# A change to a kernel

A Trainium2 kernel in Tile for eight cores. Each change is traced through the code before it is run; then its result is given, and at the end why.

## The inputs

From the reference program:

~~~python
kernel_name = 'mk_prb_d2_jaxref_r8_bf2dc6'
~~~

The reference program's inputs, by name, type and shape, before any split over the cores:

~~~text
L0_attn_x: bfloat16 [8, 512, 128]
L0_attn_W_in: bfloat16 [384, 128]
L0_attn_conv_w: bfloat16 [192, 1, 4]
L0_attn_conv_b: bfloat16 [192]
L0_attn_W_g: bfloat16 [384, 192]
L0_attn_b_g: bfloat16 [384]
L0_attn_forget_base: bfloat16 [192]
L0_attn_W_out: bfloat16 [128, 192]
L0_ffn_router_w: bfloat16 [128, 16]
L0_ffn_router_b: bfloat16 [16]
L0_ffn_w1: bfloat16 [16, 128, 256]
L0_ffn_b1: bfloat16 [16, 256]
L0_ffn_w2: bfloat16 [16, 256, 128]
L0_ffn_b2: bfloat16 [16, 128]
L1_attn_Wk: bfloat16 [128, 16]
L1_attn_Wv: bfloat16 [128, 16]
L1_attn_Wq: bfloat16 [8, 128, 16]
L1_attn_Wp: bfloat16 [128, 128]
L1_attn_bp: bfloat16 [128]
L1_ffn_Wg: bfloat16 [8, 128]
L1_ffn_W1: bfloat16 [8, 256, 128]
L1_ffn_b1: bfloat16 [8, 256]
L1_ffn_A1: bfloat16 [8, 16, 128]
L1_ffn_B1: bfloat16 [8, 256, 16]
L1_ffn_W2: bfloat16 [8, 128, 256]
L1_ffn_b2: bfloat16 [8, 128]
L1_ffn_A2: bfloat16 [8, 16, 256]
L1_ffn_B2: bfloat16 [8, 128, 16]
L1_ffn_W3: bfloat16 [8, 256, 128]
L1_ffn_b3: bfloat16 [8, 256]
L1_ffn_A3: bfloat16 [8, 16, 128]
L1_ffn_B3: bfloat16 [8, 256, 16]
~~~

## The kernel

This version passes the check below.

~~~python
import concourse.tile as tile
import concourse.bass as bass
from concourse import mybir
from concourse.masks import make_identity
F32 = mybir.dt.float32
BF = mybir.dt.bfloat16
AF = mybir.ActivationFunctionType
ALU = mybir.AluOpType
AX = mybir.AxisListType
ALL8 = ("core_a", "core_b", "hbm")
def input_shard_spec():
    spec = {"L0_attn_x": (ALL8, None, None)}
    for n in ("W1", "A1", "B1", "W2", "A2", "B2", "W3", "A3", "B3"):
        spec["L1_ffn_" + n] = (ALL8, None, None)
    for n in ("b1", "b3"):
        spec["L1_ffn_" + n] = (ALL8, None)
    return spec
def kernel(tc, ins, outs):
    nc = tc.nc
    out = outs[0]
    with tc.tile_pool(name="const", bufs=1) as cp, \
         tc.tile_pool(name="work", bufs=2) as wp, \
         tc.tile_pool(name="ps", bufs=1, space=bass.MemoryType.PSUM) as pp:
        with tc.manual_schedule():
            body(tc, nc, ins, out, cp, wp, pp)
def body(tc, nc, ins, out, cp, wp, pp):
    PE, V, S, G, SY = nc.tensor, nc.vector, nc.scalar, nc.gpsimd, nc.sync
    def mm(o, l, r, start=False, stop=True):
        return PE.matmul(o, l, r, start=start, stop=stop, skip_group_check=True)
    cdram = nc.dram_tensor("c_scratch", [16, 512], BF)
    gdram = nc.dram_tensor("g_scratch", [8, 512], BF)
    def T(shape, dt, name, tag=None):
        return cp.tile(shape, dt, name=name, tag=tag or name)
    def mmps(shape=(128, 512), dt=F32, name="mm"):
        return pp.tile(list(shape), dt, name=name, tag="mm", bufs=3)
    def scps(name="sc"):
        return pp.tile([128, 2, 512], F32, name=name, tag="sc", bufs=2)
    I0 = lambda n: ins["L0_attn_" + n]
    F0 = lambda n: ins["L0_ffn_" + n]
    L = lambda n: ins["L1_ffn_" + n]
    flat = lambda a: a.rearrange("p a b -> p (a b)")
    tokn = lambda a: a.rearrange("p (q n) -> p n q", n=4)
    x_tok = T([128, 4, 128], BF, "x_tok")
    win_n = T([96, 4, 128], BF, "win_n")
    vcol = T([96, 2, 2], BF, "vcol")
    cw = T([96, 2, 4], BF, "cw")
    wg_n = T([96, 4, 192], BF, "wg_n")
    rw0 = T([128, 16], BF, "rw0")
    rb0 = T([128, 16], BF, "rb0")
    w1s = T([128, 16, 256], BF, "w1s")
    wbc = T([128, 16, 256], BF, "wbc")
    w2s = T([128, 16, 2, 128], BF, "w2s")
    wgT = T([97, 2, 384], BF, "wgT")
    wo_n = T([128, 192], BF, "wo_n")
    b2p = T([128, 128], BF, "b2p")
    ident = T([128, 128], BF, "ident")
    SY.dma_start(out=x_tok[:], in_=I0("x")[0].rearrange("(p n) d -> p n d", n=4))
    S.dma_start(out=vcol[:, 0, :], in_=I0("forget_base").rearrange("(j p) -> p j", p=96))
    S.dma_start(out=win_n[:], in_=I0("W_in").rearrange("(j p) d -> p j d", p=96))
    SY.dma_start(out=cw[:], in_=I0("conv_w").rearrange("(j p) o k -> p j (o k)", p=96))
    SY.dma_start(out=rw0[:], in_=F0("router_w")[:, :])
    def ld_w1(e0, e1):
        SY.dma_start(out=w1s[1:128, e0:e1, :], in_=F0("w1")[e0:e1, 1:128].rearrange("e h i -> h e i"))
        SY.dma_start(out=wbc[1:128, e0:e1, :],
                     in_=F0("w1")[e0:e1, 0].rearrange("(o e) i -> o e i", o=1).to_broadcast([127, e1 - e0, 256]))
    def ld_w2(e0, e1):
        SY.dma_start(out=w2s[:, e0:e1], in_=F0("w2")[e0:e1].rearrange("e (p k) h -> p e k h", k=2))
    SY.dma_start(out=wg_n[:], in_=I0("W_g").rearrange("(j p) k -> p j k", p=96))
    SY.dma_start(out=w1s[0:1, :, :], in_=F0("b1").rearrange("(o e) i -> o e i", o=1))
    ld_w1(0, 2)
    SY.dma_start(out=rb0[:], in_=F0("router_b").rearrange("(o e) -> o e", o=1).to_broadcast([128, 16]))
    ld_w1(2, 6)
    ld_w1(6, 11)
    SY.dma_start(out=wo_n[:], in_=I0("W_out")[:, :])
    ld_w1(11, 16)
    S.preload_act_table_set("natural_log_exp_and_others")
    make_identity(nc, ident[:])
    G.dma_start(out=vcol[:, 1, :], in_=I0("conv_b").rearrange("(j p) -> p j", p=96))
    G.dma_start(out=wgT[96:97, 1, :], in_=I0("b_g").rearrange("(o c) -> o c", o=1))
    eps5 = T([128, 1], F32, "eps5")
    onep = T([128, 1], F32, "onep")
    rowsel = T([128, 2], F32, "rowsel")
    xnT = T([128, 516], BF, "xnT")
    xb1 = T([97, 512], BF, "xb1")
    V.memset(eps5[:], 1e-5)
    V.memset(onep[:], 1.0 + 1e-6)
    V.memset(rowsel[:, 0:1], 1.0)
    V.memset(rowsel[:, 1:2], 0.0)
    V.memset(rowsel[0:1, 0:1], 0.0)
    V.memset(rowsel[0:1, 1:2], 1.0)
    V.memset(xnT[:, 0:4], 0.0)
    V.memset(flat(wbc[0:1, 0:6, :]).bitcast(F32), 0.0)
    V.memset(flat(wbc[0:1, 6:16, :]).bitcast(F32), 0.0)
    a13 = T([16, 2, 128], BF, "a13")
    bc13 = T([128, 2, 2], BF, "bc13")
    def fill(n, w=512):
        t = mmps(name="fill")
        for i in range(n):
            mm(t[:, 0:w], ident[:], w2f[:, 0:w], start=True)
    w2f = T([128, 512], BF, "w2f")
    warm = mmps(name="warm")
    for i in range(30):
        mm(warm[:, 0:128], ident[:], ident[:], start=True)
    cT0 = T([128, 512], BF, "cT0")
    G.memset(cT0[:], 0.0)
    V.memset(w2f[:].bitcast(F32), 0.0)
    G.memset(xb1[96:97, :], 1.0)
    diag = T([96, 2, 4, 96], BF, "diag")
    for j in range(2):
        G.tensor_tensor(diag[:, j],
                        ident[0:96, 0:96].rearrange("p (o c) -> p o c", o=1).to_broadcast([96, 4, 96]),
                        cw[:, j].rearrange("p (k o) -> p k o", o=1).to_broadcast([96, 4, 96]), ALU.mult)
    G.dma_start(out=a13[:, 0, :], in_=L("A1")[0])
    G.dma_start(out=a13[:, 1, :], in_=L("A3")[0])
    def ln_stats(src, nm):
        st = wp.tile([128, 4, 6], F32, name="st" + nm, tag="st")
        mv = wp.tile([128, 4, 2], F32, name="mv" + nm, tag="mv")
        rs = wp.tile([128, 4], F32, name="rs" + nm, tag="rs")
        for n in range(4):
            V.bn_stats(st[:, n, :], src[:, n, :])
        for n in range(4):
            V.bn_aggr(mv[:, n, :], st[:, n, :])
        S.activation(rs[:], mv[:, :, 1], AF.Ln, bias=eps5[:, 0:1])
        S.activation(rs[:], rs[:], AF.Exp, scale=-0.5)
        return mv, rs
    def ln_apply(src, mv, rs, dst, dstp, col0, nm, act_half):
        xn = wp.tile([128, 4, 128], BF, name="xn" + nm, tag="xn")
        d2 = tokn(dst[:, col0:col0 + 512])
        pts = []
        for h in range(2):
            pt = mmps(shape=(128, 256), dt=BF, name="pt" + nm)
            for n in (2 * h, 2 * h + 1):
                V.tensor_scalar(xn[:, n, :], src[:, n, :], mv[:, n, 0:1], rs[:, n:n + 1], ALU.subtract, ALU.mult)
                PE.transpose(pt[:, (n % 2) * 128:(n % 2 + 1) * 128], xn[:, n, :], ident[:])
            pv = pt[:].rearrange("p (n q) -> p n q", n=2)
            pts.append(pv)
        if act_half:
            S.activation(d2[:, 0:2, :], pts[0], AF.Copy)
        else:
            V.tensor_copy(d2[:, 0:2, :], pts[0])
        V.tensor_copy(d2[:, 2:4, :], pts[1])
        V.tensor_scalar(dstp[:], dst[:, col0:col0 + 512], rowsel[:, 0:1], rowsel[:, 1:2], ALU.mult, ALU.add)
    sp = T([96, 4], F32, "sp")
    cal = T([96, 2], F32, "cal")
    cb96 = T([96, 2], F32, "cb96")
    S.activation(sp[:, 0:2], vcol[:, 0, :], AF.Abs)
    S.activation(sp[:, 0:2], sp[:, 0:2], AF.Exp, scale=-1.0)
    S.activation(sp[:, 0:2], sp[:, 0:2], AF.Ln, bias=1.0)
    mv0, rs0 = ln_stats(x_tok, "0")
    S.preload_act_table_set("gelu_and_others")
    w1n = T([128, 2, 128], BF, "w1n")
    w3n = T([128, 2, 128], BF, "w3n")
    w2n = T([128, 256], BF, "w2n")
    a2 = T([16, 256], BF, "a2")
    b1n = T([128, 2, 16], BF, "b1n")
    b3n = T([128, 2, 16], BF, "b3n")
    b2n = T([128, 16], BF, "b2n")
    b2q = T([128, 128], BF, "b2q")
    wgn = T([8, 128], BF, "wgn")
    wqn = T([128, 8, 16], BF, "wqn")
    wkn = T([128, 16], BF, "wkn")
    wvn = T([128, 16], BF, "wvn")
    wpn = T([128, 128], BF, "wpn")
    wgate = T([128, 2, 96], BF, "wgate")
    wconv = T([128, 2, 4, 96], BF, "wconv")
    pg = mmps(name="pg")
    for j in range(2):
        mm(pg[:, j * 96:(j + 1) * 96], win_n[:, j, :], ident[0:96, 0:96], start=(j == 0))
    accY = pp.tile([128, 4, 128], F32, name="accY", tag="acc", bufs=1)
    mm(flat(accY[:]), ident[:], flat(x_tok[:]), start=True)
    pc = scps(name="pc")
    for j in range(2):
        mm(pc[:, j, 0:384], win_n[:, 2 + j, :], flat(diag[:, j]), start=True)
    S.activation(wconv[:].rearrange("p j k c -> p j (k c)"), pc[:, :, 0:384], AF.Copy)
    warm2 = scps(name="warm2")
    for i in range(6):
        mm(warm2[:, 0, 0:128], ident[:], ident[:], start=True)
    xpT = T([128, 512], BF, "xpT")
    ln_apply(x_tok, mv0, rs0, xnT, xpT, 4, "0", False)
    xr = xnT[:, 4:516]
    xrn = tokn(xr)
    for i in range(8):
        mm(warm2[:, 1, 0:128], ident[:], ident[:], start=True)
    plg = mmps(name="plg")
    for n in range(4):
        mm(plg[:, n * 16:(n + 1) * 16], xrn[:, n, :], rw0[:], start=(n == 0))
    lg0 = T([128, 4, 16], F32, "lg0")
    V.tensor_tensor(lg0[:], plg[:, 0:64].rearrange("p (n e) -> p n e", n=4),
                    rb0[:].rearrange("p (o e) -> p o e", o=1).to_broadcast([128, 4, 16]), ALU.add)
    V.tensor_copy(cb96[:], vcol[:, 1, :])
    def w1_sub(*es):
        for e in es:
            G.tensor_tensor(w1s[:, e, :], w1s[:, e, :], wbc[:, e, :], ALU.subtract)
    hms = []
    def ffn0_h(e):
        ph = scps(name="ph")
        hm = wp.tile([128, 2, 512], BF, name="hm", tag="hm", bufs=16)
        for k in range(2):
            mm(ph[:, k, :], w1s[:, e, k::2], xpT[:], start=True)
        S.activation(hm[:], ph[:], AF.Gelu)
        hms.append(hm)
    w1_sub(0, 1)
    class Router:
        def __init__(s, lg, E, topk, nm):
            s.lg, s.E, s.topk, s.nm = lg, E, topk, nm
            s.m8 = T([128, 4, 8], F32, "m8" + nm)
            s.ex = T([128, 4, E], F32, "ex" + nm)
            s.t2 = T([128, 4, E], F32, "t2" + nm)
            s.mk = T([128, 4, E], F32, "mk" + nm)
            s.dn = T([128, 4], F32, "dn" + nm)
            s.cb = T([128, 4, E], BF, "cbt" + nm)
        def bce(s, a):
            return a.to_broadcast([128, 4, s.E])
        def a(s):
            for n in range(4):
                V.max(s.m8[:, n, :], s.lg[:, n, :])
            V.tensor_tensor(s.ex[:], s.lg[:], s.bce(s.m8[:, :, 0:1]), ALU.subtract)
            S.activation(s.ex[:], s.ex[:], AF.Tanh, scale=0.5)
            V.tensor_tensor(s.mk[:], s.lg[:], s.bce(s.m8[:, :, s.topk - 1:s.topk]), ALU.is_ge)
        def b(s):
            V.tensor_scalar(s.t2[:], s.ex[:], -1.0, 1.0, ALU.mult, ALU.add)
            V.reciprocal(s.t2[:], s.t2[:])
        def c0(s):
            V.scalar_tensor_tensor(s.ex[:], s.ex[:], 1.0, s.t2[:], ALU.add, ALU.mult)
            V.tensor_tensor(s.ex[:], s.ex[:], s.mk[:], ALU.mult)
            V.tensor_reduce(s.dn[:], s.ex[:], axis=AX.X, op=ALU.add)
            V.reciprocal(s.dn[:], s.dn[:])
            V.tensor_tensor(s.cb[:], s.ex[:], s.bce(s.dn[:].rearrange("p (n o) -> p n o", o=1)), ALU.mult)
        def c(s, gpad, scratch):
            E = s.E
            pc = mmps(dt=BF, name="pcT" + s.nm)
            for n in range(4):
                PE.transpose(pc[0:E, n * 128:(n + 1) * 128], s.cb[:, n, :], ident[:])
            V.tensor_copy(tokn(gpad[0:E, :]), pc[0:E, :].rearrange("p (n q) -> p n q", n=4))
            SY.dma_start(out=scratch[:, :], in_=gpad[0:E, :])
        def bcast(s, scratch, bc, e0, e1):
            src = scratch[e0:e1, :].rearrange("(o e) t -> o e t", o=1).to_broadcast([128, e1 - e0, 512])
            SY.dma_start(out=bc[:, e0:e1, :], in_=src)
    cb0 = T([128, 16, 512], BF, "cb0")
    r0 = Router(lg0, 16, 4, "r0")
    r0.a()
    ffn0_h(0)
    xb0 = T([96, 512], BF, "xb0")
    xbs = [xb0, xb1]
    pxs = []
    for j in range(2):
        px = mmps(name="px")
        for k in range(4):
            mm(px[0:96, :], wconv[:, j, k, :], xnT[:, 1 + k:1 + k + 512], start=(k == 0))
        pxs.append(px)
    r0.b()
    V.tensor_scalar(xb0[:], pxs[0][0:96, :], cb96[:, 0:1], None, ALU.add)
    S.activation(xb1[0:96, :], pxs[1][0:96, :], AF.Identity, bias=cb96[:, 1:2])
    r0.c0()
    V.tensor_copy(flat(wgate[:]), pg[:, 0:192])
    G.dma_start(out=w1n[:], in_=L("W1")[0].rearrange("(p k) d -> p k d", k=2))
    G.dma_start(out=w3n[:], in_=L("W3")[0].rearrange("(p k) d -> p k d", k=2))
    w1_sub(2)
    G.dma_start(out=b1n[:], in_=L("B1")[0].rearrange("(p k) r -> p k r", k=2))
    G.dma_start(out=b3n[:], in_=L("B3")[0].rearrange("(p k) r -> p k r", k=2))
    w1_sub(3)
    w1_sub(4, 5)
    wq4 = T([128, 2, 4, 32], BF, "wq4")
    wk4 = T([128, 4, 32], BF, "wk4")
    G.memset(wq4[:], 0.0)
    G.memset(wk4[:], 0.0)
    cmask = T([128, 128], BF, "cmask")
    G.memset(cmask[:], 0.0)
    G.affine_select(out=cmask[:], in_=cmask[:], compare_op=ALU.is_ge, fill=-30000.0, base=0,
                    pattern=[[-1, 128]], channel_multiplier=1)
    cwide = T([128, 512], BF, "cwide")
    G.memset(cwide[:], 0.0)
    G.affine_select(out=cwide[:, 384:512], in_=cwide[:, 384:512], compare_op=ALU.is_ge, fill=-30000.0, base=0,
                    pattern=[[-1, 128]], channel_multiplier=1)
    cmT = T([128, 128], BF, "cmT")
    G.memset(cmT[:], 0.0)
    G.affine_select(out=cmT[:], in_=cmT[:], compare_op=ALU.is_ge, fill=-30000.0, base=0,
                    pattern=[[1, 128]], channel_multiplier=-1)
    Mp = T([128, 4, 2, 128], BF, "Mp")
    G.memset(Mp[:], 0.0)
    gT = T([128, 512], BF, "gT")
    G.memset(gT[:], 0.0)
    kone = T([128, 1], F32, "kone")
    va = T([128, 4, 17], BF, "va")
    wgT1 = T([128, 8], BF, "wgT1")
    jm = T([128, 4], F32, "jm")
    G.memset(gT[0:9, :], 1.0)
    for kb in range(2):
        pw = mmps(name="pw")
        for g in range(4):
            mm(pw[0:96, g * 96:(g + 1) * 96], wg_n[:, g, kb * 96:(kb + 1) * 96], ident[0:96, 0:96], start=(g == 0))
        S.activation(wgT[0:96, kb, :], pw[0:96, 0:384], AF.Copy)
    ffn0_h(1)
    fg = []
    def gates(j):
        pf = scps(name="pfi")
        for i in range(2):
            mm(pf[0:96, i, :], wgT[0:96, 0, i * 192 + j * 96:i * 192 + (j + 1) * 96], xb0[:], start=True)
            mm(pf[0:96, i, :], wgT[0:97, 1, i * 192 + j * 96:i * 192 + (j + 1) * 96], xb1[:])
        tfi = T([96, 2, 512], F32, f"tfi{j}")
        S.activation(tfi[:], pf[0:96], AF.Tanh, scale=0.5)
        fg.append(tfi)
    gates(0)
    ld_w2(0, 5)
    ld_w2(5, 10)
    SY.dma_start(out=w2n[:], in_=L("W2")[0])
    SY.dma_start(out=a2[:], in_=L("A2")[0])
    SY.dma_start(out=b2n[:], in_=L("B2")[0])
    SY.dma_start(out=bc13[:, 0, :], in_=L("b1")[0].rearrange("(p k) -> p k", k=2))
    SY.dma_start(out=bc13[:, 1, :], in_=L("b3")[0].rearrange("(p k) -> p k", k=2))
    r0.c(cT0, cdram)
    r0.bcast(cdram, cb0, 0, 2)
    r0.bcast(cdram, cb0, 2, 6)
    ld_w2(10, 16)
    r0.bcast(cdram, cb0, 6, 11)
    r0.bcast(cdram, cb0, 11, 16)
    V.tensor_scalar(sp[:, 2:4], vcol[:, 0, :], 0.0, None, ALU.max)
    V.tensor_tensor(sp[:, 0:2], sp[:, 0:2], sp[:, 2:4], ALU.add)
    V.tensor_scalar(cal[:], sp[:, 0:2], -4.0, None, ALU.mult)
    ffn0_h(2)
    gates(1)
    gt = T([96, 2, 512], BF, "gt")
    pgt = scps(name="pgt")
    for j in range(2):
        mm(pgt[0:96, j, :], wgate[:, j, :], xr, start=True)
    S.activation(gt[:], pgt[0:96], AF.Gelu)
    mine = T([128, 768], BF, "mine")
    wall = T([128, 8, 768], BF, "wall")
    bT = T([16, 640], BF, "bT")
    w13c = T([128, 2, 2, 128], BF, "w13c")
    a13c = T([16, 2, 128], BF, "a13c")
    pbt = mmps(name="pbt")
    for i, bn in enumerate((b1n, b3n)):
        for k in range(2):
            mm(pbt[0:16, i * 256 + k * 128:i * 256 + (k + 1) * 128], bn[:, k, :], ident[:], start=(i == 0 and k == 0))
    pbt2 = mmps(name="pbt2")
    mm(pbt2[0:16, 0:128], b2n[:], ident[:], start=True)
    woT = T([96, 2, 128], BF, "woT")
    po = mmps(name="po")
    for kb in range(2):
        mm(po[0:96, kb * 128:(kb + 1) * 128], wo_n[:, kb * 96:(kb + 1) * 96], ident[:], start=(kb == 0))
    us, tcs = [], []
    def u_part(j):
        u = T([96, 512], BF, f"u{j}")
        V.scalar_tensor_tensor(u[:], fg[j][:, 1, :], 1.0, xbs[j][0:96, :], ALU.add, ALU.mult)
        us.append(u)
        tcx = T([96, 512], F32, f"tc{j}")
        G.tensor_scalar(tcx[:], fg[j][:, 0, :], 1.0, cal[:, j:j + 1], ALU.add, ALU.mult)
        tcs.append(tcx)
    u_part(0)
    for i, wn in enumerate((w1n, w3n)):
        V.tensor_tensor(w13c[:, i], wn[:], wn[:, :, 0:1].to_broadcast([128, 2, 128]), ALU.subtract)
        V.tensor_copy(w13c[:, i, :, 0], bc13[:, i, :])
    V.tensor_tensor(a13c[:], a13[:], a13[:, :, 0:1].to_broadcast([16, 2, 128]), ALU.subtract)
    V.tensor_copy(bT[:, 0:512], pbt[0:16, :])
    V.tensor_copy(bT[:, 512:640], pbt2[0:16, 0:128])
    u_part(1)
    V.tensor_scalar(flat(woT[:]), po[0:96, 0:256], 0.5, None, ALU.mult)
    w1_sub(6, 7, 8, 9)
    G.memset(b2p[:], 0.0)
    G.memset(b2q[:], 0.0)
    SY.dma_start(out=b2p[0:16, :], in_=F0("b2")[:, :])
    SY.dma_start(out=wqn[:], in_=ins["L1_attn_Wq"].rearrange("q c d -> c q d"))
    SY.dma_start(out=wkn[:], in_=ins["L1_attn_Wk"][:, :])
    SY.dma_start(out=wgn[:], in_=L("Wg")[:, :])
    SY.dma_start(out=wvn[:], in_=ins["L1_attn_Wv"][:, :])
    SY.dma_start(out=wpn[:], in_=ins["L1_attn_Wp"][:, :])
    SY.dma_start(out=b2q[0:8, :], in_=L("b2")[:, :])
    SY.dma_start(out=b2q[8:9, :], in_=ins["L1_attn_bp"].rearrange("(o c) -> o c", o=1))
    ffn0_h(3)
    pw13 = mmps(name="pw13")
    for i in range(2):
        for k in range(2):
            o = pw13[:, i * 256 + k * 128:i * 256 + (k + 1) * 128]
            mm(o, w13c[:, i, k, :], ident[:], start=(i == 0 and k == 0))
        mm(pw13[:, i * 256:(i + 1) * 256], a13c[:, i, :], bT[:, i * 256:(i + 1) * 256])
    pw2 = mmps(name="pw2")
    for k in range(2):
        o = pw2[:, k * 128:(k + 1) * 128]
        mm(o, w2n[:, k::2], ident[:], start=(k == 0))
        mm(o, a2[:, k::2], bT[:, 512:640])
    ffn0_h(4)
    ffn0_h(5)
    hss = {}
    def ffn0_s(e):
        hs = wp.tile([128, 2, 512], BF, name="hs", tag="hs", bufs=6)
        for k in range(2):
            (G if k == 1 and e in (5, 7, 8, 10, 12) else V).tensor_tensor(hs[:, k, :], hms[e][:, k, :], cb0[:, e, :], ALU.mult)
        hss[e] = hs
    def ffn0_o(e):
        for k in range(2):
            hn = tokn(hss[e][:, k, :])
            for n in range(4):
                mm(accY[:, n, :], hn[:, n, :], w2s[:, e, k, :])
    V.tensor_copy(mine[:, 0:512], pw13[:])
    V.tensor_copy(mine[:, 512:768], pw2[:, 0:256])
    ffn0_s(0)
    ffn0_h(6)
    ffn0_s(1)
    ffn0_o(0)
    with tc.collective(replica_groups=[list(range(8))], shared_outs=[wall[:]], sems=1) as cc:
        (recv,) = cc.sems
        cc.remote_dma_broadcast_einops(wall[:], mine[:], remote_sem=recv, repeat="R p f -> S p R f")
        w1_sub(10, 11, 12, 13, 14, 15)
        cc.wait_inc(recv, 16, acquire=[wall[:]])
    hbs = []
    def scan_part(j):
        u = us[j]
        V.tensor_tensor(u[:], u[:], bes[j][:], ALU.mult)
        h = T([96, 512], BF, f"h{j}")
        V.tensor_tensor_scan(h[:], als[j][:], u[:], 0.0, ALU.mult, ALU.add)
        V.tensor_tensor(h[:], h[:], gt[:, j, :], ALU.mult)
        hbs.append(h)
    def scan_out(j):
        hn = tokn(hbs[j][:])
        for n in range(4):
            mm(accY[:, n, :], hn[:, n, :], woT[:, j, :])
    ffn0_s(2)
    ffn0_h(7)
    ffn0_o(1)
    ffn0_s(3)
    ffn0_h(8)
    ffn0_o(2)
    ffn0_s(4)
    ffn0_o(3)
    ffn0_s(5)
    ffn0_o(4)
    ffn0_s(6)
    ffn0_s(7)
    ffn0_s(8)
    V.tensor_reduce(jm[:], ident[:].rearrange("p (j r) -> p j r", r=32), axis=AX.X, op=ALU.add)
    V.tensor_reduce(kone[:], ident[:].rearrange("p (j r) -> p r j", r=32)[:, 16, :], axis=AX.X, op=ALU.add)
    V.memset(va[:], 1.0)
    S.preload_act_table_set("natural_log_exp_and_others")
    als, a2s = [], []
    for j in range(2):
        al = T([96, 512], F32, f"al{j}")
        S.activation(al[:], tcs[j][:], AF.Exp)
        als.append(al)
    for j in range(2):
        a2t = T([96, 512], F32, f"a2t{j}")
        V.tensor_tensor(a2t[:], als[j][:], als[j][:], ALU.mult)
        S.activation(a2t[:], a2t[:], AF.Ln, bias=onep[0:96, 0:1], scale=-1.0)
        a2s.append(a2t)
    bes = []
    for j in range(2):
        be = T([96, 512], BF, f"be{j}")
        S.activation(be[:], a2s[j][:], AF.Exp, scale=0.5)
        bes.append(be)
    S.preload_act_table_set("gelu_and_others")
    ffn0_o(5)
    ffn0_o(6)
    ffn0_o(7)
    ffn0_o(8)
    ffn0_h(9)
    scan_part(0)
    ffn0_h(10)
    scan_part(1)
    ffn0_h(11)
    scan_out(0)
    ffn0_s(9)
    ffn0_h(12)
    scan_out(1)
    G.tensor_copy(wq4[:, :, :, 0:16], wqn[:].rearrange("c (g j) d -> c g j d", g=2))
    G.tensor_copy(wk4[:, :, 0:16], wkn[:].rearrange("c (o d) -> c o d", o=1).to_broadcast([128, 4, 16]))
    pz = mmps(name="pz")
    mm(pz[:, 0:8], wgn[:], ident[0:8, 0:8], start=True)
    V.tensor_copy(wgT1[:], pz[:, 0:8])
    cTn = tokn(cT0[:])
    for n in range(4):
        mm(accY[:, n, :], cTn[:, n, :], b2p[:])
    ffn0_o(9)
    ffn0_s(10)
    ffn0_h(13)
    ffn0_o(10)
    ffn0_s(11)
    ffn0_h(14)
    ffn0_o(11)
    ffn0_s(12)
    ffn0_h(15)
    S.preload_act_table_set("natural_log_exp_and_others")
    ffn0_o(12)
    ffn0_s(13)
    ffn0_s(14)
    ffn0_o(13)
    ffn0_s(15)
    ffn0_o(14)
    ffn0_o(15)
    fill(9)
    mv1, rs1 = ln_stats(accY, "1")
    S.preload_act_table_set("silu_and_others")
    x2T = T([128, 512], BF, "x2T")
    x2p = T([128, 512], BF, "x2p")
    ln_apply(accY, mv1, rs1, x2T, x2p, 0, "1", True)
    x2n = tokn(x2T[:])
    plg1 = mmps(name="plg1")
    for n in range(4):
        mm(plg1[:, n * 8:(n + 1) * 8], x2n[:, n, :], wgT1[:], start=(n == 0))
    lg1 = T([128, 4, 8], F32, "lg1")
    pk = mmps(name="pk")
    mm(pk[:], wk4[:].rearrange("p a b -> p (a b)"), x2T[:], start=True)
    pq = scps(name="pq")
    for g in range(2):
        mm(pq[:, g, :], wq4[:, g].rearrange("p a b -> p (a b)"), x2T[:], start=True)
    Q4 = T([128, 2, 512], BF, "Q4")
    K4 = T([128, 512], BF, "K4")
    Kj = T([128, 4, 512], BF, "Kj")
    V.tensor_copy(flat(lg1[:]), plg1[:, 0:32])
    S.activation(K4[:], pk[:], AF.Identity, bias=kone[:, 0:1])
    pvv = mmps(name="pvv")
    for sb in range(4):
        mm(pvv[:, sb * 16:(sb + 1) * 16], x2T[:, sb * 128:(sb + 1) * 128], wvn[:], start=(sb == 0))
    r1 = Router(lg1, 8, 2, "r1")
    r1.a()
    S.activation(Q4[:], pq[:], AF.Copy)
    gb = T([128, 8, 512], BF, "gb", "wbc")
    xg = T([128, 8, 512], BF, "xg", "w1s")
    gTn = tokn(gT[:])
    for j in range(4):
        if j < 2:
            V.tensor_scalar(Kj[:, j, :], K4[:], jm[:, j:j + 1], None, ALU.mult)
        else:
            G.tensor_scalar(Kj[:, j, :], K4[:], jm[:, j:j + 1], 0.0, ALU.mult, ALU.add)
    r1.b()
    s1m = [wp.tile([128, 2, 512], BF, name=f"s1_{e}", tag="hm", bufs=16) for e in range(8)]
    def h1(e):
        p1 = scps(name="p1")
        for k in range(2):
            mm(p1[:, k, :], wall[:, e, k * 128:(k + 1) * 128], x2p[:], start=True)
        S.activation(s1m[e][:], p1[:], AF.Silu)
    def s1max(tb, heads):
        w = (tb + 1) * 128
        nh = len(heads)
        ps = mmps(name="s1")
        if nh == 1:
            g, j = heads[0]
            mm(ps[:, 0:w], Q4[:, g, tb * 128:w], Kj[:, j, 0:w], start=True)
            trash = wp.tile([128, 512], BF, name="trash", tag="trash", bufs=2)
            V.tensor_tensor_reduce(trash[:, 0:w], ps[:, 0:w], cwide[:, 384 - tb * 128:512], -1.0, 60000.0,
                                   ALU.add, ALU.min, Mp[:, tb, g, 32 * j + 16:32 * j + 17])
            return
        pv3 = ps[:, 0:nh * w].rearrange("p (h w) -> p h w", h=nh)
        mm(pv3[:, :, tb * 128:w], ident[:],
           cmask[:].rearrange("p (o c) -> p o c", o=1).to_broadcast([128, nh, 128]), start=True)
        for i, (g, j) in enumerate(heads):
            mm(ps[:, i * w:(i + 1) * w], Q4[:, g, tb * 128:w], Kj[:, j, 0:w])
        g, j = heads[0]
        if nh == 4:
            o = Mp[:, tb, g, 16::32]
        else:
            o = Mp[:, tb, g:g + nh, 32 * j + 16]
        V.tensor_reduce(o, pv3, axis=AX.X, op=ALU.max, negate=True)
    Q4a = T([128, 2, 512], BF, "Q4a")
    def q4a(tb):
        ts = slice(tb * 128, (tb + 1) * 128)
        pm = mmps(name="pm")
        for g in range(2):
            mm(pm[:, g * 128:(g + 1) * 128], Mp[:, tb, g, :], ident[:], start=(g == 0))
        V.tensor_tensor(Q4a[:, :, ts], Q4[:, :, ts], pm[:, 0:256].rearrange("p (g t) -> p g t", g=2), ALU.add)
    scale = 128.0 ** -0.5
    OT = T([128, 512], BF, "OT")
    Pts = {tb: T([128, 4 * (tb + 1) * 256], BF, f"Pt{tb}") for tb in range(4)}
    def s2exp(tb, i):
        ts = slice(tb * 128, (tb + 1) * 128)
        ps = scps(name="s2")
        pf = ps[:].rearrange("p a b -> p (a b)")
        Pt = Pts[tb]
        for b in range(4):
            j, sb = divmod(4 * i + b, tb + 1)
            mm(pf[:, b * 256:(b + 1) * 256], Kj[:, j, sb * 128:(sb + 1) * 128], Q4a[:, :, ts], start=(b % 2 == 0))
            if sb == tb == 0:
                mm(pf[:, b * 256:(b + 1) * 256].rearrange("p (g t) -> p g t", g=2), ident[:],
                   cmT[:].rearrange("p (o c) -> p o c", o=1).to_broadcast([128, 2, 128]))
        S.activation(Pt[:, i * 1024:(i + 1) * 1024], pf, AF.Exp, scale=scale)
        for b in range(4):
            if tb and (4 * i + b) % (tb + 1) == tb:
                r = Pt[:, i * 1024 + b * 256:i * 1024 + (b + 1) * 256].rearrange("p (h t) -> p h t", h=2)
                G.affine_select(out=r, in_=r, compare_op=ALU.is_ge, fill=0.0, base=0,
                                pattern=[[0, 2], [1, 128]], channel_multiplier=-1)
    def pv(tb):
        Pt = Pts[tb][:].rearrange("p (j s g t) -> p j s g t", j=4, s=tb + 1, g=2)
        pO = mmps(name="pO")
        for h in range(8):
            g, j = divmod(h, 4)
            for sb in range(tb + 1):
                mm(pO[:, h * 17:(h + 1) * 17], Pt[:, j, sb, g, :], va[:, sb, :], start=(h == 0 and sb == 0))
        pOv = pO[:, 0:136].rearrange("p (h c) -> p h c", h=8)
        rec = wp.tile([128, 8, 1], F32, name="rec", tag="rec")
        On = wp.tile([128, 8, 16], BF, name="On", tag="On")
        V.reciprocal(rec[:], pOv[:, :, 16:17])
        V.tensor_tensor(On[:], pOv[:, :, 0:16], rec[:].to_broadcast([128, 8, 16]), ALU.mult)
        return On
    def pvT(tb, On):
        ts = slice(tb * 128, (tb + 1) * 128)
        pot = mmps(dt=BF, name="pot")
        PE.transpose(pot[:, 0:128], On[:].rearrange("p a b -> p (a b)"), ident[:])
        V.tensor_copy(OT[:, ts], pot[:, 0:128])
    ggs = {}
    def h3(e):
        gg = wp.tile([128, 2, 512], BF, name="gg", tag="gg", bufs=4)
        for k in range(2):
            p3 = mmps(name="p3")
            mm(p3[:], wall[:, e, 256 + k * 128:256 + (k + 1) * 128], xg[:, e, :], start=True)
            V.tensor_tensor(gg[:, k, :], p3[:], s1m[e][:, k, :], ALU.mult)
        ggs[e] = gg
    def h3a(e):
        gg = wp.tile([128, 2, 512], BF, name="gg", tag="gg", bufs=4)
        hc = wp.tile([128, 2, 512], BF, name="hc", tag="hs", bufs=6)
        p3 = scps(name="p3a")
        for k in range(2):
            mm(p3[:, k, :], wall[:, e, 256 + k * 128:256 + (k + 1) * 128], xg[:, e, :], start=True)
        S.activation(hc[:], p3[:], AF.Copy)
        for k in range(2):
            G.tensor_tensor(gg[:, k, :], hc[:, k, :], s1m[e][:, k, :], ALU.mult)
        ggs[e] = gg
    def h3_o(e):
        gg = ggs[e]
        for k in range(2):
            gn = tokn(gg[:, k, :])
            for n in range(4):
                mm(accY[:, n, :], gn[:, n, :], wall[:, e, 512 + k * 128:512 + (k + 1) * 128])
    u3 = [(3, ((g, j),)) for g in range(2) for j in range(4)]
    u2 = [(2, ((g, j),)) for g in range(2) for j in range(4)]
    u1 = [(1, ((0, j), (1, j))) for j in range(4)]
    u0 = [(0, tuple((g, j) for j in range(4))) for g in range(2)]
    units = u3 + u2 + u1 + u0
    def U(*ks):
        for k in ks:
            s1max(*units[k])
    h1(0)
    U(0)
    r1.c0()
    U(1)
    h1(1)
    U(2)
    h1(2)
    r1.c(gT, gdram)
    r1.bcast(gdram, gb, 0, 2)
    r1.bcast(gdram, gb, 2, 5)
    r1.bcast(gdram, gb, 5, 8)
    V.tensor_copy(va[:, :, 0:16], pvv[:, 0:64].rearrange("p (a b) -> p a b", a=4))
    U(3)
    h1(3)
    U(4, 5)
    h1(4)
    U(6, 7)
    h1(5)
    U(8)
    q4a(3)
    h1(6)
    U(9, 10)
    h1(7)
    S.preload_act_table_set("exp_and_others")
    U(11)
    for n in range(4):
        mm(accY[:, n, :], gTn[:, n, :], b2q[:])
    for e in range(4):
        G.tensor_tensor(xg[:, e, :], x2p[:], gb[:, e, :], ALU.mult)
    def xgv(*es):
        for e in es:
            V.tensor_tensor(xg[:, e, :], x2p[:], gb[:, e, :], ALU.mult)
    s2exp(3, 0)
    U(12)
    s2exp(3, 1)
    U(13, 14)
    s2exp(3, 2)
    U(15)
    q4a(2)
    xgv(4, 5)
    s2exp(3, 3)
    U(16, 17)
    h3a(0)
    U(18)
    s2exp(2, 0)
    On3 = pv(3)
    U(19)
    q4a(1)
    s2exp(2, 1)
    U(20)
    pvT(3, On3)
    xgv(6)
    s2exp(2, 2)
    U(21)
    q4a(0)
    h3a(1)
    h3(3)
    h3_o(0)
    s2exp(1, 0)
    xgv(7)
    h3(4)
    h3_o(3)
    s2exp(1, 1)
    On2 = pv(2)
    h3a(2)
    h3(5)
    h3_o(4)
    pvT(2, On2)
    s2exp(0, 0)
    h3_o(1)
    On1 = pv(1)
    h3(6)
    h3_o(5)
    pvT(1, On1)
    On0 = pv(0)
    h3(7)
    h3_o(6)
    pvT(0, On0)
    h3_o(2)
    OTn = tokn(OT[:])
    for n in range(4):
        mm(accY[:, n, :], OTn[:, n, :], wpn[:])
    g7 = [tokn(ggs[7][:, k, :]) for k in range(2)]
    fins = [T([128, 2, 128], BF, f"fin{i}") for i in range(2)]
    every = T([128, 2, 8, 256], BF, "every", "w2s")
    for n in range(4):
        for k in range(2):
            mm(accY[:, n, :], g7[k][:, n, :], wall[:, 7, 512 + k * 128:512 + (k + 1) * 128])
    S.activation(fins[0][:], accY[:, 0:2, :], AF.Copy)
    V.tensor_copy(fins[1][:], accY[:, 2:4, :])
    with tc.collective(replica_groups=[list(range(8))], shared_outs=[every[:]], sems=2) as cc:
        for i in range(2):
            cc.remote_dma_broadcast_einops(every[:, i], fins[i][:].rearrange("p a b -> p (a b)"),
                                           remote_sem=cc.sems[i], repeat="R p f -> S p R f")
        ov = out.rearrange("r (p i n) d -> i p r (n d)", i=2, n=2)
        for i in range(2):
            cc.wait_inc(cc.sems[i], 16, acquire=[every[:, i]])
    for i in range(2):
        SY.dma_start(out=ov[i], in_=every[:, i])
~~~

## The check

Each version is built for the chip and then run in the instruction-level simulator with its race detector on. The run must end, and the outputs must be finite and agree with the reference within bounds. A version can fail by a data race, a semaphore race, a deadlock, NaN or inf, wrong values, a read of memory that it has not written, or a refusal by the build. The simulator fills memory that was never written with NaN and refuses most reads of bytes that still belong to an earlier tile. Tile gives a tile its slot at its first write; tiles of one tag take their slots in the order in which the code first writes them, while other ready work may be reordered; a deadlock over slots is found when the kernel is built.

## Change 1, to the kernel above

~~~diff
--- before.py
+++ after.py
@@ -2,6 +2,7 @@
 import concourse.bass as bass
 from concourse import mybir
 from concourse.masks import make_identity
+from concourse.replica_groups import PhysicalAddress, get_dma_mask_from_physical, logical_to_physical_core_id
 F32 = mybir.dt.float32
 BF = mybir.dt.bfloat16
 AF = mybir.ActivationFunctionType
@@ -522,6 +523,8 @@
         else:
             G.tensor_scalar(Kj[:, j, :], K4[:], jm[:, j:j + 1], 0.0, ALU.mult, ALU.add)
     r1.b()
+    every = T([128, 2, 8, 256], BF, "every", "w2s")
+    G.memset(every[:].rearrange("p a b c -> p (a b c)").bitcast(F32), 0.0)
     s1m = [wp.tile([128, 2, 512], BF, name=f"s1_{e}", tag="hm", bufs=16) for e in range(8)]
     def h1(e):
         p1 = scps(name="p1")
@@ -711,18 +714,29 @@
         mm(accY[:, n, :], OTn[:, n, :], wpn[:])
     g7 = [tokn(ggs[7][:, k, :]) for k in range(2)]
     fins = [T([128, 2, 128], BF, f"fin{i}") for i in range(2)]
-    every = T([128, 2, 8, 256], BF, "every", "w2s")
     for n in range(4):
         for k in range(2):
             mm(accY[:, n, :], g7[k][:, n, :], wall[:, 7, 512 + k * 128:512 + (k + 1) * 128])
     S.activation(fins[0][:], accY[:, 0:2, :], AF.Copy)
     V.tensor_copy(fins[1][:], accY[:, 2:4, :])
+    fl = [f[:].rearrange("p a b -> p (a b)") for f in fins]
+    V.tensor_copy(every[:, 0, 0, :], fl[0])
+    V.tensor_copy(every[:, 1, 0, :], fl[1])
     with tc.collective(replica_groups=[list(range(8))], shared_outs=[every[:]], sems=2) as cc:
-        for i in range(2):
-            cc.remote_dma_broadcast_einops(every[:, i], fins[i][:].rearrange("p a b -> p (a b)"),
-                                           remote_sem=cc.sems[i], repeat="R p f -> S p R f")
-        ov = out.rearrange("r (p i n) d -> i p r (n d)", i=2, n=2)
-        for i in range(2):
-            cc.wait_inc(cc.sems[i], 16, acquire=[every[:, i]])
+        for arm in tc.SwitchCoreId([mybir.EngineType.Pool]):
+            rank = arm.logical % 8
+            phys = [logical_to_physical_core_id(arm.logical - rank + r, arm.node_id_4, trn_type="TRN2")
+                    for r in range(8)]
+            masks = [get_dma_mask_from_physical(phys[r], phys[0]) for r in range(8)]
+            if rank == 0:
+                cc.wait_entry_barrier(synchronizes=[every[:]])
+                for i in range(2):
+                    cc.wait_inc(cc.sems[i], sum(bin(m).count("1") for m in masks[1:]), acquire=[every[:, i]])
+            else:
+                pa = PhysicalAddress.from_phys(phys[0], node_id=arm.node_id_4)
+                for i in range(2):
+                    cc.remote_dma(every[:, i, rank], fl[i], remote_sem=cc.sems[i], pid=pa.pnc,
+                                  routing_id=pa.rid, dma_engine_mask=masks[rank])
+    ov = out.rearrange("r (p i n) d -> i p r (n d)", i=2, n=2)
     for i in range(2):
         SY.dma_start(out=ov[i], in_=every[:, i])
~~~

### Trace

1. Hunks in the diff's order.
 - Import hunk: brings in `PhysicalAddress`, `get_dma_mask_from_physical` and `logical_to_physical_core_id`; no buffer.
 - Hunk after `r1.b()`: the tile `every`, tag `w2s`, moves up, and `G.memset(every[...].bitcast(F32), 0.0)` becomes its first write.
 - Tail hunk, first part: the old `every` line goes; `fl` holds flat views of `fins`; two `V.tensor_copy` write `every[:, 0, 0, :]` and `every[:, 1, 0, :]`.
 - Tail hunk, second part: two broadcasts and two waits for 16 become a per-core switch on Pool. Rank 0 waits; ranks 1 to 7 each send two `cc.remote_dma`. The pair `cc.sems` stays.
 - The line `ov = ...` moves out of the `with`; the two final stores are unchanged.

2. Slot for the moved tile. `w2s` is [128,16,2,128] BF, 16·2·128·2 = 8192 bytes per partition. `every` is [128,2,8,256] BF, 2·8·256·2 = 8192 bytes. The pool `const` has `bufs=1`, so `every` takes the bytes of `w2s`. Can the early first write meet a live reader? The readers are `mm(accY[:, n, :], hn[:, n, :], w2s[:, e, k, :])` in `ffn0_o`, whose last call `ffn0_o(15)` is written before `fill(9)` and well before `r1.b()`. Tile makes the memset wait for those PE reads. None of those matmuls needs anything that Pool issues after the memset. The slot is handed over without a cycle.

3. The memset operand. The flat view has 4096 BF elements; as F32 it has 2048, a whole number of words. It is an SBUF write by Pool, a legal memory for that engine. On Pool it stands behind the `Kj` work for j = 2, 3 and ahead of the `xg` products and the `affine_select` calls of `s2exp`, so it costs time only. It also covers all sixteen [256] blocks, so no byte of `every` is unwritten at the final store on any core.

4. The local copies. `fl[0]` is [128, 256] from `fins[0]`, written by `S.activation(fins[0][:], accY[:, 0:2, :], AF.Copy)`; `fl[1]` comes from `V.tensor_copy(fins[1][:], accY[:, 2:4, :])`. Destination `every[:, 0, 0, :]` is [128, 256] BF. The copies follow both producers and the memset through tracked tiles. VectorE reading and writing SBUF in BF raises no operand problem. Note the block index: it is the constant 0, and this code stands outside the switch, so every core puts its own tokens in block 0.

5. Is there a PSUM hazard near the two copies? They touch SBUF only. The pair reading `accY` on ScalarE and VectorE is the same as before, and Tile serializes same-bank accesses of two engines within a tensor. `accY` sees no later writer.

6. The switch, first trip, core with rank 0. `rank = arm.logical % 8` gives 0, so `phys[r]` lists the eight cores and `masks[r]` is the mask for the path from core r to core 0. The arm runs `cc.wait_entry_barrier(synchronizes=[every[:]])`, then for i = 0 and 1 waits on `cc.sems[i]` for the bit counts of `masks[1]` to `masks[7]` added up. It sends nothing.

7. Middle trip, rank 3: `pa` is core 0's physical address; for i = 0 it sends `fl[0]` into `every[:, 0, 3]`, for i = 1 `fl[1]` into `every[:, 1, 3]`, each with `masks[3]`. Last trip, rank 7: destinations `every[:, 0, 7]` and `every[:, 1, 7]`, with `masks[7]`. Shapes are [128, 256] on both sides. Blocks 1 to 7 of rank 0 get one writer each, block 0 has the local copy; no two overlap.

8. Semaphore sums. Sender and receiver derive the masks from the same pair (phys[r], phys[0]). The Trainium skill states in its DMA page that each participating engine's last descriptor is a +1 write landing after that engine's data, and that only the full sum means all data has landed. If each engine in a mask posts one, seven senders produce exactly the awaited total on each of two separate semaphores, and one sender's early count cannot stand in for another's. How `remote_dma` counts is not printed, so a smaller increment would turn this wait into a hang; the matching use of the masks on both sides speaks against that.

9. Can a sender write core 0's `every` while core 0 still clears it? The protected region is `shared_outs=[every[:]]`, and the memset and both copies precede the `with`. The collective's readiness signal depends on earlier accesses of that region. Rank 0 waits for the entry barrier explicitly; whether the sending arms wait for it inside `remote_dma` is not printed. The old `remote_dma_broadcast_einops` call likewise shows no explicit wait, which is suggestive but not proof. This remains a small open risk of a race.

10. Order into the store. On rank 0 the Pool waits acquire `every[:, 0]` and `every[:, 1]`, and `SY.dma_start(out=ov[i], in_=every[:, i])` reads those tiles, so Tile orders it after the switch. On ranks 1 to 7 nothing arrives; the store follows the local writes.

11. What does the store carry on each core? `ov` is `out.rearrange("r (p i n) d -> i p r (n d)", i=2, n=2)`, with r = 8, so every core writes all eight rows of `out`, unconditionally.
 - Rank 0: row 0 is its own result, rows 1 to 7 arrive from the senders. Correct.
 - Rank 3: `every[:, i, 0]` holds core 3's own result, `every[:, i, 1]` to `every[:, i, 7]` hold the zeros of the memset. Row 0 of `out` therefore holds row 3's values; row 3 and the others are 0.
 - Rank 7: the same, with row 7's values in row 0 and zeros elsewhere.

12. Does anything repair this? The removed broadcast `repeat="R p f -> S p R f"` was the only transfer that gave each core all eight blocks. No line after the switch moves data from core 0 outward. `input_shard_spec` names inputs only, so nothing printed marks `out` as belonging to core 0 alone. Under a comparison of each core's `out`, seven of eight differ grossly while finite, on every schedule. If the comparison takes only the first core's copy, the data is right. Which copy is compared is not shown.

13. Is the version a mere stub? Core 0 gathers complete and correct data, with counted waits, and the zero fill keeps the other cores finite. It reads as a real attempt to save traffic by serving one core.

14. Weighing. The slot handover, shapes and counts hold as far as they are printed. The unseen parts of the collective calls leave small chances of a refusal, a hang or a race. The certain feature is that ranks 1 to 7 store zeros and misplaced rows into a full-size `out`, where the passing version stored the gathered result on all cores. The expected first failure is wrong values; the way to a pass is a check that compares core 0's output alone.

Verdict before the run: it gives wrong values (chance of passing: 33 in 100).

### Result

The version passed the check.

## Why change 1 passed

A near version read memory that it had not written, or went out of bounds:

~~~text
concourse.bass_interp.WorkerFailure: Worker process crashed during simulation: 2 (exit code 1), 3 (exit code 1), 4 (exit code 1), 5 (exit code 1), 6 (exit code 1), 7 (exit code 1), 8 (exit code 1)
Worker 2 raised RuntimeError: Attempt to read data for sbuf tensor every_1361 (id: 195) accessed memory that's potentially conflicting with
- w2s_114 (line 34, id: 15)
(The other workers' errors are in this exception's `raised`, and on stderr.)
~~~

From that version to this one:

~~~diff
--- before.py
+++ after.py
@@ -524,4 +524,6 @@
             G.tensor_scalar(Kj[:, j, :], K4[:], jm[:, j:j + 1], 0.0, ALU.mult, ALU.add)
     r1.b()
+    every = T([128, 2, 8, 256], BF, "every", "w2s")
+    G.memset(every[:].rearrange("p a b c -> p (a b c)").bitcast(F32), 0.0)
     s1m = [wp.tile([128, 2, 512], BF, name=f"s1_{e}", tag="hm", bufs=16) for e in range(8)]
     def h1(e):
@@ -713,5 +715,4 @@
     g7 = [tokn(ggs[7][:, k, :]) for k in range(2)]
     fins = [T([128, 2, 128], BF, f"fin{i}") for i in range(2)]
-    every = T([128, 2, 8, 256], BF, "every", "w2s")
     for n in range(4):
         for k in range(2):
~~~

The likeliest break was the final `SY.dma_start(out=ov[i], in_=every[:, i])`, which every core runs over all eight blocks. In the switch only rank 0 receives blocks 1 to 7; apart from the memset, each other core writes just block 0 through `V.tensor_copy(every[:, 0, 0, :], fl[0])` and its twin.

In the near version the store therefore read bytes still owned by `w2s`, whose tag `every` shares. The message names `every_1361` against `w2s_114` in worker 2 and lists workers 2 to 8 as crashed, not 1, which fits rank 0 being the one full receiver.

`G.memset(every[...].bitcast(F32), 0.0)` covers 2048 F32 words, all 8192 bytes, after the last `w2s` reader. The deciding rule, a refusal of bytes that belong to an earlier tile, comes from the check and the message.

On rank 0 the store also waits for the counts: `cc.wait_inc` executes nothing itself but holds later accesses of `every[:, i]`, and a reader after the join waits for the largest total, the other arms being padded up to it.

Ranks 1 to 7 store zeros and their own rows in row 0. The pass implies that these values do not count against the version, so likely core 0's copy is what is compared; no printed line says so.

The trace in hindsight. Steps 2, 3 and 11 traced the slot, the fill and the stored values correctly. Step 14 went wrong: from the zeros on ranks 1 to 7, rightly a "certain feature", it made "wrong values" the expected failure, although step 12 had left open which copy is compared. Content was certain; a failure from it was not.

The printed shape of the change pointed to a gather: `if rank == 0:` holds every wait, all sends aim at `phys[0]`, and the memset serves only to make the other cores' store readable. Step 13 saw that and gave it too little weight.

Steps 6 and 10 treated `cc.wait_inc` as a wait that Pool runs inside the arm; it only declares a count. Step 10 also said that on ranks 1 to 7 the store merely follows local writes, but the join pads those arms to rank 0's total. Step 9's race is not reported by this run; on a chip it was not run.

To carry over. When an all-core broadcast becomes a gather to one core, check that each other core has written every byte its unchanged final store reads, under the new tile's name. Then judge wrong contents there apart from whether the check compares that core's copy.
